# A change to a kernel

A Trainium2 kernel in Tile for eight cores. Each change is traced through the code before it is run; then its result is given, and at the end why.

## The inputs

From the reference program:

~~~python
kernel_name = 'mk_decoder_preln_d1_seqx_r4_b41b0b'
~~~

The reference program's inputs, by name, type and shape, before any split over the cores:

~~~text
x: bfloat16 [2, 512, 512]
ctx_2048: bfloat16 [2, 1024, 512]
L0_attn_Wq: bfloat16 [512, 512]
L0_attn_Wk: bfloat16 [512, 512]
L0_attn_Wv: bfloat16 [512, 512]
L0_attn_Wo: bfloat16 [512, 512]
L0_attn_gamma: bfloat16 [32]
L0_attn_beta: bfloat16 [32]
L0_xattn_Wq: bfloat16 [512, 512]
L0_xattn_bq: bfloat16 [512]
L0_xattn_Wkv: bfloat16 [512, 1024]
L0_xattn_bkv: bfloat16 [1024]
L0_xattn_Wp: bfloat16 [512, 512]
L0_xattn_bp: bfloat16 [512]
L0_ffn_gate_w: bfloat16 [8, 512]
L0_ffn_w1: bfloat16 [8, 352, 512]
L0_ffn_w2: bfloat16 [8, 352, 512]
L0_ffn_w3: bfloat16 [8, 512, 352]
L0_ffn_sw1: bfloat16 [704, 512]
L0_ffn_sw2: bfloat16 [704, 512]
L0_ffn_sw3: bfloat16 [512, 704]
~~~

## The kernel

This version passes the check below. Parts that the changes do not touch are left out, as marked.

~~~python
import math
import numpy as np
import ml_dtypes
import concourse.bass as bass
from concourse import mybir
F32 = mybir.dt.float32
# ... lines 7 to 12 stand in the diff
AX = mybir.AxisListType
ET = mybir.EngineType
GROUPS = [list(range(8))]
CORES = ("core_a", "core_b", "hbm")
LN255 = math.log(255.0)
QS = 1.0 / math.sqrt(32.0)
def input_shard_spec():
    return {
        "x": ("core_a", ("core_b", "hbm"), None),
        "ctx_2048": ("core_a", ("core_b", "hbm"), None),
        "L0_attn_Wq": (CORES, None),
        "L0_attn_Wk": (CORES, None),
        "L0_attn_Wv": (CORES, None),
        "L0_ffn_w1": (CORES, None, None),
        "L0_ffn_w2": (CORES, None, None),
        "L0_ffn_w3": (CORES, None, None),
    }
def _const_tables():
    p = np.arange(128)
    ident = np.eye(128)
    same = (p[:, None] // 32) == (p[None, :] // 32)
    cent = np.eye(128) - same / 32.0
    tri = (p[:, None] <= p[None, :]).astype(np.float64)
# ... lines 36 to 46 stand in the diff
    ctab, stab = _const_tables()
    cdram = nc.inline_tensor(ctab, name="ctab")
    sdram = nc.inline_tensor(stab, name="stab")
    def vcopy(out, in_):
        V.tensor_copy(out, in_)
    def scopy(out, in_):
        S.copy(out, in_)
    def exchange(cc, sem, out, in_, **pattern):
        inc = cc.remote_dma_broadcast_einops(out, in_, remote_sem=cc.sems[sem], **pattern)
        cc.wait_inc(cc.sems[sem], inc, acquire=[out])
    GATHER = dict(repeat="R p f -> S p R f")
    SWAP = dict(rearrange="R P S F -> S P R F")
    with (
        tc.sbuf_pool(name="w", bufs=1) as W,
        tc.sbuf_pool(name="wk", bufs=2) as K,
    ):
        lpool = tc.sbuf_pool(name="L", bufs=1)
        L = lpool.__enter__()
        xpool = tc.psum_pool(name="px", bufs=1)
        PX = xpool.__enter__()
        ppool = tc.psum_pool(name="p1", bufs=1)
        PS = ppool.__enter__()
        def pss(shape=(128, 2, 512), dt=F32):
            return PS.tile(list(shape), dt, name="s", tag="s", bufs=2)
        def psb(shape=(128, 512), dt=F32):
            return PS.tile(list(shape), dt, name="b", tag="b", bufs=3)
        def pst8():
            return psb((128, 8, 128), BF)
        def pso(shape=(128, 512)):
            return PX.tile(list(shape), F32, name="o", tag="o", bufs=1)
        def rstd(mv, n, name):
            rs = K.tile([128, n], F32, name=name, bufs=1)
            V.tensor_scalar(rs[:], mv, 1e-5, None, ALU.add)
            G.tensor_tensor(rs[:], rs[:], mhalf[:, 0:n], ALU.pow)
            return rs
        def ln_row(src, name):
            st = K.tile([128, 6], F32, name=name + "st", bufs=1)
            mv = K.tile([128, 2], F32, name=name + "mv", bufs=1)
# ... lines 85 to 102 stand in the diff
            replica_groups=GROUPS,
            shared_outs=[xnA[:], vamall[:], KT[:], VA[:], oA[:]],
            sems=5,
        )
        cc = col.__enter__()
        gb = W.tile([32, 2], BF, name="gb")
        S.dma_start(out=gb[:, 0:1], in_=ins["L0_attn_gamma"][:].unsqueeze(1))
        S.dma_start(out=gb[:, 1:2], in_=ins["L0_attn_beta"][:].unsqueeze(1))
        xown = W.tile([128, 512], BF, name="xown")
        D.dma_start(out=xown[:], in_=ins["x"][0])
        cons = W.tile([128, 516], BF, name="cons")
        S.dma_start(out=cons[:], in_=cdram[:, :])
        ident, cent, rep, bo = cons[:, 0:128], cons[:, 128:256], cons[:, 256:384], cons[:, 384:388]
        tri = cons[:, 388:516]
        w64 = L.tile([64, 3, 512], BF, name="w64")
        for i, n in enumerate(("L0_attn_Wq", "L0_attn_Wk", "L0_attn_Wv")):
            D.dma_start(out=w64[:, i, :], in_=ins[n][:, :])
        brow = W.tile([1, 2048], BF, name="brow")
        S.dma_start(out=brow[:, 0:1024], in_=ins["L0_xattn_bkv"][:].unsqueeze(0))
        cx = L.tile([128, 2, 512], BF, name="cx")
        D.dma_start(out=cx[:], in_=ins["ctx_2048"][0].rearrange("(a p) c -> p a c", p=128))
        wkv = L.tile([128, 4, 1024], BF, name="wkv")
# ... lines 125 to 135 stand in the diff
        ones = W.tile([1, 256], BF, name="ones")
        G.memset(ones[:], 1.0)
        wact = K.tile([1, 1], F32, name="wact", bufs=1)
        S.activation(wact[:], mhalf[0:1, 0:1], AF.Exp)
        wz = W.tile([128, 512], BF, name="wz")
        V.memset(wz[:], 0.0)
        def keep_warm(n, get):
            pw = get()
            for _ in range(n):
                P.matmul(pw[:], wz[:, 0:128], wz[:], start=True, stop=True)
        keep_warm(8, psb)
        mv, rs = ln_row(xown[:], "l1")
        pb = psb()
        P.matmul(pb[:, 0:2], rep[0:32, :], gb[:], start=True, stop=True)
        gcol = W.tile([128, 2], F32, name="gcol")
        bcol = W.tile([128, 1], BF, name="bcol")
        scopy(gcol[:], pb[:, 0:2])
        scopy(bcol[:], pb[:, 1:2])
        xn = L.tile([128, 512], BF, name="xn")
        V.tensor_scalar(xn[:], xown[:], mv[:, 0:1], rs[:], ALU.subtract, ALU.mult)
        ps = psb((128, 4, 128), BF)
        for i in range(4):
            P.transpose(ps[:, i, :], xn[:, i * 128 : (i + 1) * 128], ident)
        xnS = L.tile([128, 512], BF, name="xnS")
        vcopy(xnS[:], ps[:].rearrange("p a b -> p (a b)"))
# ... lines 161 to 168 stand in the diff
            t = pool.tile([128, 4, n], BF, name=name)
            eng.dma_start(out=t[:], in_=ins[name][:, :].rearrange("(a p) c -> p a c", p=128))
# ... lines 171 to 198 stand in the diff
        for i in range(8):
            P.transpose(ps[:, i, :], cx[:, i % 2, (i // 2) * 128 : (i // 2 + 1) * 128], ident)
        scopy(cxT[:].rearrange("p a (t b) -> p (a t) b", t=2), ps[:])
        wT = L.tile([128, 3, 4, 64], BF, name="wT")
        ps = pss()
        psv = ps[:].rearrange("p a (m c o) -> p (a m) c o", m=2, c=4)
        for m in range(3):
            for c in range(4):
                P.matmul(psv[:, m, c, :], w64[:, m, c * 128 : (c + 1) * 128], (cent if m < 2 else ident)[0:64, 0:64], start=True, stop=True)
        scopy(wT[:], psv[:, 0:3, :, :])
        pb = psb()
        P.matmul(pb[:, 0:1], cent, bcol[:], start=True, stop=True)
        betac = W.tile([128, 1], F32, name="betac")
        scopy(betac[:], pb[:, 0:1])
        kq = L.tile([128, 2, 512], BF, name="kq")
        kqi = L.tile([128, 2, 512], I16, name="kqi")
        am = K.tile([128, 2, 16], F32, name="am", bufs=1)
        iv = K.tile([128, 2, 16], F32, name="iv", bufs=1)
        pks = []
        for c in range(2):
            pk = psb()
            pks.append(pk[:].rearrange("p (h d) -> p h d", d=32))
            P.matmul(pk[:], ones[:, 0:128], brow[:, 0:512], start=True, stop=False)
            for a in range(4):
                P.matmul(pk[:], cxT[:, a, c * 128 : (c + 1) * 128], wkv[:, a, 0:512], start=False, stop=a == 3)
            V.tensor_reduce(am[:, c, :], pks[c], AX.X, ALU.max, apply_absolute_value=True)
        V.tensor_scalar(am[:], am[:], 1.0 / 127.0, 1e-8, ALU.mult, ALU.max)
        V.reciprocal(iv[:], am[:])
        for c in range(2):
            V.tensor_tensor(kqi[:, c, :].rearrange("p (h d) -> p h d", d=32), pks[c], iv[:, c, :].unsqueeze(2).to_broadcast([128, 16, 32]), ALU.mult)
        G.tensor_tensor(
            kq[:].rearrange("p c (h d) -> p (c h) d", d=32),
            kqi[:].rearrange("p c (h d) -> p (c h) d", d=32),
            am[:].rearrange("p a b -> p (a b)").unsqueeze(2).to_broadcast([128, 32, 32]),
            ALU.mult,
        )
        ps = pss()
        for m in range(2):
            for c in range(4):
                for b in range(2):
                    P.matmul(ps[64 * b : 64 * b + 64, m, :], wT[:, m, c, :], xnA[:, 4 * b : 4 * b + 4, c * 128 : (c + 1) * 128], start=c == 0, stop=c == 3)
        qkT = L.tile([128, 2, 512], BF, name="qkT")
        sq = L.tile([128, 2, 512], BF, name="sq")
        S.activation(qkT[:, 0, :], ps[:, 0, :], AF.Identity, bias=betac[:], scale=1.0)
        V.tensor_scalar(qkT[:, 1, :], ps[:, 1, :], betac[:], None, ALU.add)
        pvv = pso()
        for blk in range(8):
            for c in range(4):
                P.matmul(pvv[:, blk * 64 : blk * 64 + 64], xnA[:, blk, c * 128 : (c + 1) * 128], wT[:, 2, c, :], start=c == 0, stop=c == 3)
        aT = [L.tile([128, 4, n], BF, name=f"aT{t}") for t, n in enumerate((512, 384, 384))]
        aTs = [aT[0][:], aT[1][:], aT[2][:, :, 0:256], aT[2][:, :, 256:384]]
        psc = {}
        def scores(k):
            psc[k] = (pss(), pss())
            for t, c in (((0, 0),), ((1, 0),), ((2, 0), (3, 256)))[k]:
                n = 512 - 128 * t
                for bh in (0, 2, 1, 3):
                    r = slice(32 * bh, 32 * bh + 32)
                    P.matmul(psc[k][bh // 2][:, bh % 2, c : c + n], qkT[r, 1, t * 128 : (t + 1) * 128], qkT[r, 0, t * 128 : 512], start=True, stop=True)
        def square(k, i):
            n = 512 if k == 0 else 384
            S.activation(aT[k][:, 2 * i : 2 * i + 2, :], psc[k][i][:, :, 0:n], AF.Square)
        def causal(t):
            m = aTs[t][:, :, 0:128]
            V.tensor_tensor(m, m, tri.unsqueeze(1).to_broadcast([128, 4, 128]), ALU.mult)
# ... lines 264 to 272 left out
        for m in range(2):
            V.tensor_tensor(sq[:, m, :], qkT[:, m, :], qkT[:, m, :], ALU.mult)
        pv = psb()
        for m in range(2):
            for t in range(4):
                P.matmul(pv[:, 16 * m + 4 * t : 16 * m + 4 * t + 4], sq[:, m, t * 128 : (t + 1) * 128], bo, start=True, stop=True)
        ve = L.tile([128, 2, 4, 4], F32, name="ve")
        V.tensor_scalar(ve[:].rearrange("p a b c -> p (a b c)"), pv[:, 0:32], 1e-5, None, ALU.add)
        rkv = L.tile([128, 4, 4], F32, name="rkv")
        V.reciprocal(rkv[:], ve[:, 1, :, :])
        den0 = L.tile([128, 2, 4, 2], F32, name="den0")
        for b in range(2):
            V.tensor_scalar(den0[:, b], ve[:, 0, :, 2 * b : 2 * b + 2], 32e-5, None, ALU.mult)
        vx = L.tile([128, 4, 4, 33], BF, name="vx")
        for b in range(2):
            V.tensor_tensor(
                vx[:, :, 2 * b : 2 * b + 2, 0:32],
                pvv[:, 256 * b : 256 * b + 256].rearrange("p (t h d) -> p t h d", t=4, h=2),
                rkv[:, :, 2 * b : 2 * b + 2].unsqueeze(3).to_broadcast([128, 4, 2, 32]),
                ALU.mult,
            )
        vcopy(vx[:, :, :, 32:33], rkv[:].unsqueeze(3))
        vam = W.tile([128, 4], F32, name="vam")
        vT = L.tile([128, 4, 256], F32, name="vT")
        pvTs = []
        def values(half):
            pvT = psb((128, 2, 256))
            pvTs.append(pvT)
            for a in range(2):
                j = 2 * half + a
                P.matmul(pvT[:, a, :], brow[:, 512 + j * 128 : 640 + j * 128], ones[:], start=True, stop=False)
                for c in range(4):
                    P.matmul(pvT[:, a, :], wkv[:, c, 512 + j * 128 : 640 + j * 128], cxT[:, c, :], start=False, stop=c == 3)
            V.tensor_reduce(vam[:, 2 * half : 2 * half + 2], pvT[:], AX.X, ALU.max, apply_absolute_value=True)
        values(0)
        scores(1)
        square(1, 0)
        square(1, 1)
        causal(0)
        values(1)
        exchange(cc, 1, vamall[:], vam[:], **GATHER)
        scores(2)
        square(2, 0)
        square(2, 1)
        for half in range(2):
            S.copy(vT[:, 2 * half : 2 * half + 2, :], pvTs[half][:])
        causal(1)
        causal(2)
        causal(3)
        pav = pss()
        for tq in range(4):
            weighted(tq)
        o1 = L.tile([128, 2, 4, 2, 32], BF, name="o1")
        pov = pav[:, :, 0:264].rearrange("p a (x d) -> p a x d", d=33)
        den = K.tile([128, 2, 8], F32, name="den", bufs=1)
        V.tensor_tensor(den[:], pov[:, :, :, 32], den0[:].rearrange("p a t h -> p a (t h)"), ALU.add)
# ... lines 329 to 335 stand in the diff
        scopy(ksl[:].rearrange("p a (t b) -> p (a t) b", t=2), ps[:])
        exchange(cc, 2, KT[:].rearrange("p r a b -> p r (a b)"), ksl[:].rearrange("p a b -> p (a b)"), **GATHER)
        vs = K.tile([128, 4], F32, name="vs", bufs=1)
        vi = K.tile([128, 4], F32, name="vi", bufs=1)
        V.tensor_reduce(vs[:], vamall[:].rearrange("p r j -> p j r"), AX.X, ALU.max)
        V.tensor_scalar(vs[:], vs[:], 1.0 / 127.0, 1e-8, ALU.mult, ALU.max)
        V.reciprocal(vi[:], vs[:])
        vqi = L.tile([128, 4, 256], I16, name="vqi")
        vq = L.tile([128, 4, 256], BF, name="vq")
        for j in range(4):
# ... lines 346 to 382 stand in the diff
        scopy(vsl[:].rearrange("p c (j b) -> p (c j) b", j=4), ps[:])
        exchange(cc, 3, VA[:].rearrange("p r a b -> p r (a b)"), vsl[:].rearrange("p a b -> p (a b)"), **GATHER)
        col.__exit__(None, None, None)
        py = pso()
        P.matmul(py[:], ident, xown[:], start=True, stop=False)
        for j in range(4):
            P.matmul(py[:], o1T[:, j, :], woT[:, j, :], start=False, stop=j == 3)
        mv, rs = ln_row(py[:], "l2")
# ... lines 391 to 399 stand in the diff
            P.matmul(pq[:], xn2T[:, a, :], wq2[:, a, :], start=False, stop=a == 3)
        ffn_w3((scopy, scopy))
        pqv = pq[:].rearrange("p (h d) -> p h d", d=32)
        qam = K.tile([128, 16], F32, name="qam", bufs=1)
        qiv = K.tile([128, 16], F32, name="qiv", bufs=1)
        qqi = W.tile([128, 16, 32], I16, name="qqi")
        qn = W.tile([128, 16, 32], BF, name="qn")
        qzv = qz[:].rearrange("p (j g) q -> p j g q", g=4)
        V.tensor_reduce(qam[:], pqv, AX.X, ALU.max, apply_absolute_value=True)
        V.tensor_scalar(qam[:], qam[:], QS / 127.0, 1e-8, ALU.mult, ALU.max)
        V.reciprocal(qiv[:], qam[:])
        V.tensor_scalar(qiv[:], qiv[:], -QS, None, ALU.mult)
        def quantise(a, b, eng):
            V.tensor_tensor(qqi[:, a:b, :], pqv[:, a:b, :], qiv[:, a:b].unsqueeze(2).to_broadcast([128, b - a, 32]), ALU.mult)
            eng.tensor_tensor(qn[:, a:b, :], qqi[:, a:b, :], qam[:, a:b].unsqueeze(2).to_broadcast([128, b - a, 32]), ALU.mult)
        def spread(a, b, get):
            ps = get()
            for i in range(a // 4, b // 4):
                P.transpose(ps[:, i - a // 4, :], qn[:, 4 * i : 4 * i + 4, :].rearrange("p h d -> p (h d)"), ident)
            for g in range(4):
                r = slice(32 * g, 32 * g + 32)
                (vcopy if g < 2 else scopy)(qzv[r, a // 4 : b // 4, g, :], ps[r, 0 : (b - a) // 4, :])
        quantise(0, 4, V)
        spread(0, 4, pst8)
        quantise(4, 16, G)
        gT = W.tile([128, 4, 8], BF, name="gT")
        ps = pst8()
        for a in range(4):
            P.transpose(ps[:, a, 0:8], gwn[:, a * 128 : (a + 1) * 128], ident[0:8, 0:8])
        vcopy(gT[:], ps[:, 0:4, 0:8])
        ppool.__exit__(None, None, None)
# ... lines 431 to 444 stand in the diff
        PIECES = ((4, 2), (6, 2), (0, 4))
        SLOTS, FIRST = {2: 2, 4: 2}, 1
        sp, mn, es, rTs, pts, raws = {}, {}, {}, {}, {}, {}
        def st_S(h, x):
            if h > 15:
                return
            r0, n = PIECES[x]
            ps = PS.tile([128, n, 256], F32, name=f"S{n}", tag=f"S{n}", bufs=SLOTS[n])
            for u in range(n // 2):
                P.matmul(ps[:, 2 * u : 2 * u + 2, :], qz[:, h, :], KT[:, r0 + 2 * u : r0 + 2 * u + 2, h // 4, :], start=True, stop=True)
            sp[h, x] = ps
        def st_red(h, x):
            if h > 15:
                return
            prev = mn.get(h)
            mn[h] = K.tile([128, 1], F32, name="mn", bufs=8)
            junk = K.tile([128, PIECES[x][1] * 256], BF, name="junk", bufs=1)
            V.tensor_scalar(
                junk[:], sp[h, x][:].rearrange("p a b -> p (a b)"), LN255, 3.0e38 if prev is None else prev[:], ALU.add, ALU.min, accum_out=mn[h][:]
            )
        def st_exp(h, x):
            if h not in es:
                es[h] = K.tile([128, 8, 256], U8, name="e", bufs=3)
            r0, n = PIECES[x]
            S.activation(es[h][:, r0 : r0 + n, :].rearrange("p a b -> p (a b)"), sp[h, x][:].rearrange("p a b -> p (a b)"), AF.Exp, bias=mn[h][:], scale=-1.0, accum_out=acc[:, h, x : x + 1])
        def st_T(h, half):
            if h < 0:
                return
            pt = PS.tile([128, 4, 128], BF, name="t", tag="t", bufs=1)
            for i in range(4):
                P.transpose(pt[:, i, :], es[h][:, 4 * half + i, :].bitcast(BF), ident)
            pts[h, half] = pt
        def st_ev(h, half, copy):
            if h < 0:
                return
            raw = K.tile([128, 4, 128], U16, name="raw", bufs=3)
            copy(raw[:], pts[h, half][:].bitcast(U16))
            raws[h, half] = raw
        def st_un(h, half):
            if h < 0:
                return
            rT = K.tile([128, 4, 2, 128], BF, name="rT", bufs=3)
            G.tensor_copy(rT[:], raws[h, half][:].bitcast(U8).rearrange("p r (q b) -> p r b q", b=2))
            rTs[h, half] = rT
        def st_PV(h, half):
            if h < 0:
                return
            for i in range(8):
                P.matmul(po[:, h * 32 : h * 32 + 32], rTs[h, half][:, i // 2, i % 2, :], VA[:, 4 * half + i // 2, i % 2, h * 32 : h * 32 + 32], start=half == FIRST and i == 0, stop=half != FIRST and i == 7)
        for x in (2, 0, 1):
            st_S(0, x)
            st_red(0, x)
        st_S(1, 2)
        po = pso()
        for h in range(16):
            st_exp(h, 0)
            st_T(h - 1, 0)
            st_red(h + 1, 2)
            st_S(h + 1, 0)
            st_ev(h - 1, 0, vcopy)
            st_un(h - 1, 0)
            st_exp(h, 1)
            st_red(h + 1, 0)
            st_PV(h - 1, 1)
            st_S(h + 1, 1)
            st_T(h, 1)
            st_exp(h, 2)
            st_red(h + 1, 1)
            st_ev(h, 1, scopy)
            if h == 0:
                spread(4, 16, lambda: PS.tile([128, 4, 128], BF, name="t", tag="t", bufs=1))
            st_un(h, 1)
            st_S(h + 2, 2)
            st_PV(h - 1, 0)
        st_T(15, 0)
        st_ev(15, 0, vcopy)
        st_un(15, 0)
        st_PV(15, 1)
        st_PV(15, 0)
        rsum = K.tile([128, 16], F32, name="rsum", bufs=1)
        V.tensor_reduce(rsum[:], acc[:], AX.X, ALU.add)
        V.reciprocal(rsum[:], rsum[:])
        o2 = W.tile([128, 512], BF, name="o2")
        V.tensor_tensor(
            o2[:].rearrange("p (h d) -> p h d", d=32),
            po[:].rearrange("p (h d) -> p h d", d=32),
            rsum[:].unsqueeze(2).to_broadcast([128, 16, 32]),
            ALU.mult,
        )
        ppool.__exit__(None, None, None)
        xpool.__exit__(None, None, None)
        man.__exit__(None, None, None)
# ... lines 537 to 543 stand in the diff
            return PS.tile(list(shape), F32, name="o", tag="o", bufs=1)
        o2T = transpose4(o2[:], "o2T", vcopy, pst)
        py = pso()
        P.matmul(py[:], ones[:, 0:128], brow[:, 1536:2048], start=True, stop=False)
        for j in range(4):
            P.matmul(py[:], o2T[:, j, :], wp2[:, j, :], start=False, stop=j == 3)
        x2 = W.tile([128, 512], F32, name="x2")
        V.tensor_tensor(x2[:], py[:], x1[:], ALU.add)
        mv, rs = ln_row(x2[:], "l3")
        x3f = W.tile([128, 512], F32, name="x3f")
        xhl = W.tile([128, 2, 512], BF, name="xhl")
        V.tensor_scalar(xhl[:, 0, :], x2[:], mv[:, 0:1], rs[:], ALU.subtract, ALU.mult)
# ... lines 556 to 631 stand in the diff
~~~

## The check

Each version is built for the chip and then run in the instruction-level simulator with its race detector on. The run must end, and the outputs must be finite and agree with the reference within bounds. A version can fail by a data race, a semaphore race, a deadlock, NaN or inf, wrong values, a read of memory that it has not written, or a refusal by the build. The simulator fills memory that was never written with NaN and refuses most reads of bytes that still belong to an earlier tile. Tile gives a tile its slot at its first write; tiles of one tag take their slots in the order in which the code first writes them, while other ready work may be reordered; a deadlock over slots is found when the kernel is built. The race detector takes semaphore waits and drains, with what follows from them, as order. Queue order serves between TensorE's matmuls and transposes, except in the row-tile case below; on another engine it does not order a compute instruction's write after an earlier compute instruction's read, whatever the distance. It also counts as data races, when nothing orders them, two engines on one PSUM bank and 32-partition quadrant, reads included; two matmuls from different row tiles of one tiling mode into one bank and quadrant; and two Pool instructions in which different Q7 cores both read or both write the same 16 partitions, the cores being counted from each operand's start partition. A wait on an engine's compute instruction covers its earlier compute instructions. Most reads of SBUF or PSUM bytes last written under another tensor's name are refused, padding included.

## Change 1, to the kernel above

~~~diff
--- before.py
+++ after.py
@@ -7,6 +7,7 @@
 BF = mybir.dt.bfloat16
 U16 = mybir.dt.uint16
 U8 = mybir.dt.uint8
+I32 = mybir.dt.int32
 I16 = mybir.dt.int16
 AF = mybir.ActivationFunctionType
 ALU = mybir.AluOpType
@@ -36,11 +37,9 @@
     bo = ((p[:, None] // 32) == np.arange(4)[None, :]) / 32.0
     rep = np.zeros((128, 128))
     rep[:32] = np.arange(32)[:, None] == (p[None, :] % 32)
-    sel = np.zeros((8, 8, 128))
-    for e in range(8):
-        sel[e, e, :] = 1.0
+    slot = np.broadcast_to(np.arange(1, 129)[None, :], (128, 128))
     c = np.concatenate([ident, cent, rep, bo, tri], axis=1)
-    return c.astype(ml_dtypes.bfloat16), sel.reshape(8, 1024).astype(ml_dtypes.bfloat16)
+    return c.astype(ml_dtypes.bfloat16), slot.astype(ml_dtypes.bfloat16)
 def kernel(tc, ins, outs):
     nc = tc.nc
     V, S, P, G, D = nc.vector, nc.scalar, nc.tensor, nc.gpsimd, nc.sync
@@ -85,18 +84,18 @@
             V.bn_stats(st[:], src)
             V.bn_aggr(mv[:], st[:])
             return mv, rstd(mv[:, 1:2], 1, name + "rs")
-        def transpose4(src, name, copy, get):
+        def transpose4(src, name, copy, get, pool=W):
             ps = get()
             for i in range(4):
                 P.transpose(ps[:, i, :], src[:, i * 128 : (i + 1) * 128], ident)
-            o = W.tile([128, 4, 128], BF, name=name)
+            o = pool.tile([128, 4, 128], BF, name=name)
             copy(o[:], ps[:, 0:4, :])
             return o
         xnA = L.tile([128, 8, 512], BF, name="xnA")
         vamall = W.tile([128, 8, 4], F32, name="vamall")
         KT = W.tile([128, 8, 4, 256], BF, name="KT", tag="KT")
         VA = W.tile([128, 8, 2, 512], BF, name="VA", tag="VA")
-        oA = W.tile([128, 8, 64], BF, name="oA")
+        oA = L.tile([128, 8, 64], BF, name="oA")
         man = tc.manual_schedule(engines={ET.PE, ET.DVE, ET.Activation, ET.Pool, ET.SP})
         man.__enter__()
         col = tc.collective(
@@ -125,11 +124,12 @@
         wkvd = ins["L0_xattn_Wkv"][:, :].rearrange("(a p) c -> p a c", p=128)
         D.dma_start(out=wkv[:, :, 0:512], in_=wkvd[:, :, 0:512])
         pid = D.partition_id()
-        r32 = pid * 32
-        rx = (pid // 2) * 112 + 256
-        ch = (pid % 2) * 256
+        sh = (pid // 4) * 352
+        sc = (pid % 4) * 128
         mhalf = W.tile([128, 8], F32, name="mhalf")
         G.memset(mhalf[:], -0.5)
+        eul = W.tile([128, 8], F32, name="eul")
+        G.memset(eul[:], math.e)
         warm = W.tile([128, 1], F32, name="warm")
         G.tensor_tensor(warm[:], mhalf[:, 0:1], mhalf[:, 0:1], ALU.mult)
         G.tensor_tensor(warm[:], warm[:], mhalf[:, 0:1], ALU.pow)
@@ -161,8 +161,8 @@
         exchange(cc, 0, xnA[:], xnS[:], **GATHER)
         qz = W.tile([128, 16, 128], BF, name="qz")
         G.memset(qz[:], 0.0)
-        fsl = W.tile([128, 5312], BF, name="fsl")
-        G.memset(fsl[96:128, 5056:5312], 0.0)
+        fsl = W.tile([128, 5440], BF, name="fsl")
+        G.memset(fsl[96:128, 4800:5440], 0.0)
         gate = K.tile([1, 8], BF, name="gate", bufs=1)
         D.dma_start(out=gate[:], in_=xnS[0:1, 0:8])
         def load_w(name, n, eng, pool):
@@ -171,28 +171,24 @@
             return t
         D.dma_start(out=wkv[:, :, 512:1024], in_=wkvd[:, :, 512:1024])
         wo1n = load_w("L0_attn_Wo", 512, D, L)
-        wq2 = load_w("L0_xattn_Wq", 512, D, W)
+        wq2 = load_w("L0_xattn_Wq", 512, D, L)
         D.dma_start(out=brow[:, 1024:1536], in_=ins["L0_xattn_bq"][:].unsqueeze(0))
-        f1n = L.tile([128, 3, 512], BF, name="f1n")
-        f2n = L.tile([128, 3, 512], BF, name="f2n")
-        f3n = L.tile([128, 4, 384], BF, name="f3n")
-        f1x = L.tile([112, 256], BF, name="f1x")
-        f2x = L.tile([112, 256], BF, name="f2x")
-        f3x = L.tile([128, 2, 112], BF, name="f3x")
-        for t, tx, a, b in ((f1n, f1x, "L0_ffn_w1", "L0_ffn_sw1"), (f2n, f2x, "L0_ffn_w2", "L0_ffn_sw2")):
-            D.dma_start(out=t[:, 0:2, :], in_=ins[a][0, 0:256, :].rearrange("(a p) c -> p a c", p=128))
-            D.dma_start(out=t[0:96, 2, :], in_=ins[a][0, 256:352, :])
-            D.dma_start(out=t[96:128, 2, :], in_=ins[b][bass.ds(r32, 32), :])
-            D.dma_start(out=tx[:], in_=ins[b][bass.ds(rx, 112), bass.ds(ch, 256)])
-        D.dma_start(out=f3n[:, :, 0:352], in_=ins["L0_ffn_w3"][0].rearrange("(a p) c -> p a c", p=128))
-        D.dma_start(out=f3n[:, :, 352:384], in_=ins["L0_ffn_sw3"][:, bass.ds(r32, 32)].rearrange("(a p) c -> p a c", p=128))
-        D.dma_start(out=f3x[:], in_=ins["L0_ffn_sw3"][bass.ds(ch, 256), bass.ds(rx, 112)].rearrange("(a p) c -> p a c", p=128))
+        f1n = L.tile([128, 3, 640], BF, name="f1n")
+        f2n = L.tile([128, 3, 640], BF, name="f2n")
+        f3n = L.tile([128, 5, 352], BF, name="f3n")
+        for t, a, b in ((f1n, "L0_ffn_w1", "L0_ffn_sw1"), (f2n, "L0_ffn_w2", "L0_ffn_sw2")):
+            D.dma_start(out=t[:, 0:2, 0:512], in_=ins[a][0, 0:256, :].rearrange("(a p) c -> p a c", p=128))
+            D.dma_start(out=t[0:96, 2, 0:512], in_=ins[a][0, 256:352, :])
+            D.dma_start(out=t[:, 0:2, 512:640], in_=ins[b][bass.ds(sh, 256), bass.ds(sc, 128)].rearrange("(a p) c -> p a c", p=128))
+            D.dma_start(out=t[0:96, 2, 512:640], in_=ins[b][bass.ds(sh + 256, 96), bass.ds(sc, 128)])
+        D.dma_start(out=f3n[:, 0:4, :], in_=ins["L0_ffn_w3"][0].rearrange("(a p) c -> p a c", p=128))
+        D.dma_start(out=f3n[:, 4, :], in_=ins["L0_ffn_sw3"][bass.ds(sc, 128), bass.ds(sh, 352)])
         wp2 = load_w("L0_xattn_Wp", 512, D, W)
         D.dma_start(out=brow[:, 1536:2048], in_=ins["L0_xattn_bp"][:].unsqueeze(0))
         gwn = W.tile([8, 512], BF, name="gwn")
         D.dma_start(out=gwn[:], in_=ins["L0_ffn_gate_w"][:, :])
-        sel = W.tile([8, 8, 128], BF, name="sel")
-        D.dma_start(out=sel[:].rearrange("p a b -> p (a b)"), in_=sdram[:, :])
+        slot = W.tile([128, 128], BF, name="slot")
+        D.dma_start(out=slot[:], in_=sdram[:, :])
         V.tensor_scalar(w64[:, 0:2, :], w64[:, 0:2, :], gcol[0:64, 0:1], None, ALU.mult)
         cxT = L.tile([128, 4, 256], BF, name="cxT")
         ps = pst8()
@@ -329,7 +325,7 @@
         V.reciprocal(den[:], den[:])
         V.tensor_tensor(o1[:].rearrange("p b t h d -> p b (t h) d"), pov[:, :, :, 0:32], den[:].unsqueeze(3).to_broadcast([128, 2, 8, 32]), ALU.mult)
         exchange(cc, 4, oA[:], o1[:].rearrange("p b t h d -> p (b t) (h d)"), **SWAP)
-        ksl = W.tile([128, 4, 256], BF, name="ksl")
+        ksl = L.tile([128, 4, 256], BF, name="ksl")
         ps = pst8()
         for i in range(8):
             P.transpose(ps[:, i, :], kq[:, i % 2, (i // 2) * 128 : (i // 2 + 1) * 128], ident)
@@ -346,37 +342,39 @@
             V.tensor_scalar(vqi[:, j, :], vT[:, j, :], vi[:, j : j + 1], None, ALU.mult)
         for j in range(4):
             V.tensor_scalar(vq[:, j, :], vqi[:, j, :], vs[:, j : j + 1], None, ALU.mult)
-        woT = W.tile([128, 4, 512], BF, name="woT")
+        woT = L.tile([128, 4, 512], BF, name="woT")
         for half in range(2):
             ps = pst8()
             for i in range(8):
                 P.transpose(ps[:, i, :], wo1n[:, i % 4, (2 * half + i // 4) * 128 : (2 * half + i // 4 + 1) * 128], ident)
             scopy(woT[:, 2 * half : 2 * half + 2, :].rearrange("p a (t b) -> p (a t) b", t=4), ps[:])
+        ROWS = (128, 128, 96)
         def ffn_w12(m, copies):
-            src, srx = ((f1n, f1x), (f2n, f2x))[m]
+            src, o = (f1n, f2n)[m], 1760 * m
             for half in range(2):
-                ps = pst8()
-                for i in range(6):
-                    P.transpose(ps[:, i, :], src[:, i % 3, (2 * half + i // 3) * 128 : (2 * half + i // 3 + 1) * 128], ident)
-                P.transpose(ps[:, 6, 0:112], srx[:, half * 128 : (half + 1) * 128], ident[0:112, 0:112])
-                o = 1760 * m + 768 * half
-                copies[half](fsl[:, o : o + 768], ps[:, 0:6, :].rearrange("p a b -> p (a b)"))
-                o = 1760 * m + 1536 + 112 * half
-                copies[half](fsl[:, o : o + 112], ps[:, 6, 0:112])
+                ps = psb((128, 1024), BF)
+                n = 0
+                for a, i in [(2 * half + a, i) for a in range(2) for i in range(3)] + ([(4, 0)], [(4, 1), (4, 2)])[half]:
+                    w = ROWS[i]
+                    P.transpose(ps[:, n : n + w], src[0:w, i, a * 128 : (a + 1) * 128], ident[0:w, 0:w])
+                    n += w
+                copies[half](fsl[:, o : o + n], ps[:, 0:n])
+                o += n
         def ffn_w3(copies):
-            for half in range(2):
-                ps = pst8()
-                for i in range(6):
-                    j = 6 * half + i
-                    P.transpose(ps[:, i, :], f3n[:, j % 4, (j // 4) * 128 : (j // 4 + 1) * 128], ident)
-                P.transpose(ps[0:112, 6, :], f3x[:, half, :], ident)
-                o = 3520 + 768 * half
-                copies[half](fsl[:, o : o + 768], ps[:, 0:6, :].rearrange("p a b -> p (a b)"))
-                o = 5056 + 128 * half
-                copies[half](fsl[0:112, o : o + 128], ps[0:112, 6, :])
+            ps = psb((128, 1024), BF)
+            for j in range(8):
+                P.transpose(ps[:, j * 128 : (j + 1) * 128], f3n[:, j % 4, (j // 4) * 128 : (j // 4 + 1) * 128], ident)
+            copies[0](fsl[:, 3520:4544], ps[:])
+            ps = psb((128, 1024), BF)
+            for j in range(2):
+                P.transpose(ps[:, j * 128 : (j + 1) * 128], f3n[:, 4, j * 128 : (j + 1) * 128], ident)
+            for j in range(5):
+                P.transpose(ps[0:96, 256 + j * 128 : 384 + j * 128], f3n[:, j, 256:352], ident)
+            copies[1](fsl[:, 4544:4800], ps[:, 0:256])
+            copies[1](fsl[0:96, 4800:5440], ps[0:96, 256:896])
         ffn_w12(0, (scopy, scopy))
-        o1T = transpose4(oA[:].rearrange("p a b -> p (a b)"), "o1T", vcopy, pst8)
-        vsl = W.tile([128, 2, 512], BF, name="vsl")
+        o1T = transpose4(oA[:].rearrange("p a b -> p (a b)"), "o1T", vcopy, pst8, L)
+        vsl = L.tile([128, 2, 512], BF, name="vsl")
         ps = pst8()
         for i in range(8):
             P.transpose(ps[:, i, :], vq[:, i % 4, bass.ds(i // 4, 128, step=2)], ident)
@@ -391,9 +389,9 @@
         x1 = W.tile([128, 512], F32, name="x1")
         ffn_w12(1, (scopy, scopy))
         scopy(x1[:], py[:])
-        xn2 = W.tile([128, 512], BF, name="xn2")
+        xn2 = L.tile([128, 512], BF, name="xn2")
         V.tensor_scalar(xn2[:], py[:], mv[:, 0:1], rs[:], ALU.subtract, ALU.mult)
-        xn2T = transpose4(xn2[:], "xn2T", vcopy, pst8)
+        xn2T = transpose4(xn2[:], "xn2T", vcopy, pst8, L)
         pq = pso()
         P.matmul(pq[:], ones[:, 0:128], brow[:, 1024:1536], start=True, stop=False)
         for a in range(4):
@@ -431,14 +429,22 @@
         lpool.__exit__(None, None, None)
         fpool = tc.sbuf_pool(name="F", bufs=1)
         F = fpool.__enter__()
-        FA = F.tile([128, 8, 5312], BF, name="FA")
+        FA = F.tile([128, 8, 5440], BF, name="FA")
         with tc.collective(replica_groups=GROUPS, shared_outs=[FA[:]], sems=1) as cc:
             exchange(cc, 0, FA[:], fsl[:], **GATHER)
-        w12 = FA[:, :, 0:3520].rearrange("p r (m x) -> p r m x", m=2)
-        w12m = w12[:, :, :, 0:1536].rearrange("p r m (c i) -> p r m c i", c=4)
-        w12x = w12[:, :, :, 1536:1760].rearrange("p r m (c i) -> p r m c i", c=2)
-        w3m = FA[:, :, 3520:5056].rearrange("p r (i c) -> p r i c", i=3)
-        w3x = FA[0:112, :, 5056:5312]
+        W12OFF = (0, 352, 832, 1184)
+        def w12(e, m, a, i):
+            o = 1760 * m + W12OFF[a] + 128 * i
+            return FA[:, e, o : o + 128]
+        def w12s(g, m, a, i):
+            o = 1760 * m + (704, 1536, 1664)[i]
+            return FA[:, 4 * g + a, o : o + ROWS[i]]
+        def w3(e, i, a, b):
+            o = 3520 + 512 * i if i < 2 else 4800
+            return FA[0 : ROWS[i], e, o + a : o + b]
+        def w3s(g, i, a, b):
+            o = 4544 + 128 * i if i < 2 else 5312
+            return FA[0 : ROWS[i], 4 * g + a // 128 : 4 * g + b // 128, o : o + 128]
         ppool = tc.psum_pool(name="p2", bufs=1)
         PS = ppool.__enter__()
         acc = W.tile([128, 16, 3], F32, name="acc")
@@ -537,7 +543,7 @@
         ppool = tc.psum_pool(name="p3", bufs=1)
         PS = ppool.__enter__()
         def pss(shape=(128, 2, 512), dt=F32):
-            return PS.tile(list(shape), dt, name="s", tag="s", bufs=3)
+            return PS.tile(list(shape), dt, name="s", tag="s", bufs=2)
         def pst(shape=(128, 8, 128), dt=BF):
             return PS.tile(list(shape), dt, name="t", tag="t", bufs=1)
         def pso(shape=(128, 512)):
@@ -556,76 +562,140 @@
         V.tensor_scalar(x3f[:], x2[:], mv[:, 0:1], rs[:], ALU.subtract, ALU.mult)
         V.tensor_tensor(xhl[:, 1, :], x3f[:], xhl[:, 0, :], ALU.subtract)
         x3T = transpose4(xhl[:, 0, :], "x3T", vcopy, pst)
-        x3L = transpose4(xhl[:, 1, :], "x3L", scopy, pst)
-        pg = pso()
-        for i in range(8):
-            P.matmul(pg[:, 0:8], (x3T if i < 4 else x3L)[:, i % 4, :], gT[:, i % 4, :], start=i == 0, stop=i == 7)
-        m8 = K.tile([128, 8], F32, name="m8", bufs=1)
-        V.max(m8[:], pg[:, 0:8])
-        nm = K.tile([128, 1], F32, name="nm", bufs=1)
-        V.tensor_scalar(nm[:], m8[:, 0:1], -1.0, None, ALU.mult)
-        pe = K.tile([128, 8], F32, name="pe", bufs=1)
-        psm = K.tile([128, 1], F32, name="psm", bufs=1)
-        S.activation(pe[:], pg[:, 0:8], AF.Exp, bias=nm[:], scale=1.0, accum_out=psm[:])
-        V.reciprocal(psm[:], psm[:])
-        comb = K.tile([128, 8], F32, name="comb", bufs=1)
-        combh = K.tile([128, 8], BF, name="combh", bufs=1)
-        V.tensor_scalar(comb[:], pg[:, 0:8], m8[:, 1:2], psm[:], ALU.is_ge, ALU.mult)
-        V.tensor_tensor(combh[:], comb[:], pe[:], ALU.mult)
-        ps = pst()
-        P.transpose(ps[0:8, 0, :], combh[:], ident)
-        combT = K.tile([8, 128], BF, name="combT", bufs=1)
-        vcopy(combT[:], ps[0:8, 0, :])
-        combB = K.tile([128, 8, 128], BF, name="combB", bufs=1)
-        for half in range(2):
-            pcb = PS.tile([128, 4, 128], F32, name="t", tag="t", bufs=1)
-            for i in range(4):
-                P.matmul(pcb[:, i, :], sel[:, 4 * half + i, :], combT[:], start=True, stop=True)
-            scopy(combB[:, 4 * half : 4 * half + 4, :], pcb[:])
-        hs = {}
-        def ffn_h(e):
+        def shared_h(g, ph, m):
+            for i in range(3):
+                for a in range(4):
+                    P.matmul(ph[0 : ROWS[i], m, i * 128 : (i + 1) * 128], w12s(g, m, a, i), x3T[:, a, :], start=a == 0, stop=a == 3)
+        def gated(ph, name):
+            sl = K.tile([128, 3, 128], BF, name="sl", bufs=2)
+            hT = W.tile([128, 3, 128], BF, name=name)
+            for r, c in ((128, slice(0, 2)), (96, slice(2, 3))):
+                S.activation(sl[0:r, c, :], ph[0:r, 0, 0:384].rearrange("p (i t) -> p i t", i=3)[:, c, :], AF.Silu)
+                V.tensor_tensor(hT[0:r, c, :], sl[0:r, c, :], ph[0:r, 1, 0:384].rearrange("p (i t) -> p i t", i=3)[:, c, :], ALU.mult)
+            return hT
+        def route():
+            x3L = transpose4(xhl[:, 1, :], "x3L", scopy, pst)
+            pg = pso()
+            for i in range(8):
+                P.matmul(pg[:, 0:8], (x3T if i < 4 else x3L)[:, i % 4, :], gT[:, i % 4, :], start=i == 0, stop=i == 7)
+            return pg
+        def choose(pg):
+            m8 = K.tile([128, 8], F32, name="m8", bufs=1)
+            V.max(m8[:], pg[:, 0:8])
+            mask = K.tile([128, 8], BF, name="mask", bufs=1)
+            V.tensor_scalar(mask[:], pg[:, 0:8], m8[:, 1:2], None, ALU.is_ge)
+            lg = K.tile([128, 8], F32, name="lg", bufs=1)
+            V.tensor_scalar(lg[:], pg[:, 0:8], m8[:, 0:1], None, ALU.subtract)
+            return mask, lg
+        def place(mask):
+            pp = pst((128, 8), F32)
+            P.matmul(pp[:], tri, mask[:], start=True, stop=True)
+            posm = K.tile([128, 8], BF, name="posm", bufs=1)
+            V.tensor_tensor(posm[:], pp[:], mask[:], ALU.mult)
+            pc = pst((1, 8), F32)
+            P.matmul(pc[:], tri[:, 127:128], mask[:], start=True, stop=True)
+            cnt = K.tile([1, 1], I32, name="cnt", bufs=1)
+            V.tensor_reduce(cnt[:], pc[:], AX.X, ALU.max)
+            return posm, cnt
+        def weigh(mask, lg):
+            pe = K.tile([128, 8], F32, name="pe", bufs=1)
+            psm = K.tile([128, 1], F32, name="psm", bufs=1)
+            G.tensor_tensor(pe[:], eul[:], lg[:], ALU.pow)
+            V.tensor_reduce(psm[:], pe[:], AX.X, ALU.add)
+            V.reciprocal(psm[:], psm[:])
+            combh = K.tile([128, 8], BF, name="combh", bufs=1)
+            V.scalar_tensor_tensor(combh[:], pe[:], psm[:], mask[:], ALU.mult, ALU.mult)
+            return combh
+        def dispatch(k, posm):
+            oh = K.tile([128, 8, 64], BF, name="oh", bufs=2)
+            V.tensor_tensor(
+                oh[:], slot[:, 64 * k : 64 * k + 64].unsqueeze(1).to_broadcast([128, 8, 64]), posm[:].unsqueeze(2).to_broadcast([128, 8, 64]), ALU.is_equal
+            )
+            xg = W.tile([128, 4, 4, 128], BF, name="xg")
+            for p in range(4):
+                px = PS.tile([128, 4, 128], F32, name="u", tag="u", bufs=2)
+                for a in range(4):
+                    P.matmul(px[:, a, :], xhl[:, 0, a * 128 : (a + 1) * 128], oh[:, 2 * p : 2 * p + 2, :], start=True, stop=True)
+                (vcopy if p % 2 == 0 else scopy)(xg[:, p, :, :], px[:])
+            return oh, xg
+        def returns(oh, combh, name):
+            ohc = K.tile([128, 8, 64], BF, name="ohc", bufs=1)
+            V.tensor_tensor(ohc[:], oh[:], combh[:].unsqueeze(2).to_broadcast([128, 8, 64]), ALU.mult)
+            ps = PS.tile([128, 4, 128], BF, name="u", tag="u", bufs=2)
+            for p in range(4):
+                P.transpose(ps[:, p, :], ohc[:, 2 * p : 2 * p + 2, :].rearrange("p e s -> p (e s)"), ident)
+            ohT = W.tile([128, 4, 128], BF, name=name)
+            vcopy(ohT[:], ps[:])
+            return ohT
+        def expert_h(p, xg):
             ph = pss([128, 2, 512])
+            phv = ph[:, :, 0:384].rearrange("p m (i e s) -> p m i e s", i=3, e=2)
             for m in range(2):
-                for ic in range(3):
-                    for cc in range(4):
-                        P.matmul(ph[:, m, ic * 128 : (ic + 1) * 128], w12m[:, e, m, cc, ic * 128 : (ic + 1) * 128], x3T[:, cc, :], start=cc == 0, stop=cc == 3)
-            sl = K.tile([128, 384], BF, name="sl", bufs=2)
-            S.activation(sl[:], ph[:, 0, 0:384], AF.Silu)
-            hT = W.tile([128, 3, 128], BF, name=f"hT{e}")
-            V.tensor_tensor(hT[:].rearrange("p a b -> p (a b)"), sl[:], ph[:, 1, 0:384], ALU.mult)
-            V.tensor_tensor(hT[:, 0:2, :], hT[:, 0:2, :], combB[:, e, :].unsqueeze(1).to_broadcast([128, 2, 128]), ALU.mult)
-            V.tensor_tensor(hT[0:96, 2, :], hT[0:96, 2, :], combB[0:96, e, :], ALU.mult)
-            hs[e] = hT
-        def ffn_hx():
-            ph = pss([128, 2, 512])
-            for m in range(2):
-                for p in range(4):
-                    for cc in range(4):
-                        P.matmul(ph[0:112, m, p * 128 : (p + 1) * 128], w12x[:, 2 * p + cc // 2, m, cc % 2, :], x3T[:, cc, :], start=cc == 0, stop=cc == 3)
-            sl = K.tile([112, 512], BF, name="slx", bufs=1)
-            S.activation(sl[:], ph[0:112, 0, :], AF.Silu)
-            hT = W.tile([112, 4, 128], BF, name="hTx")
-            V.tensor_tensor(hT[:].rearrange("p a b -> p (a b)"), sl[:], ph[0:112, 1, :], ALU.mult)
-            hs["x"] = hT
+                for i in range(3):
+                    for e in range(2):
+                        for a in range(4):
+                            P.matmul(phv[:, m, i, e, :], w12(2 * p + e, m, a, i), xg[:, p, a, 64 * e : 64 * e + 64], start=a == 0, stop=a == 3)
+            return gated(ph, f"hT{p}")
+        def expert_y(p, hT, ranges, name="yS"):
+            yS = W.tile([128, 512], BF, name=f"{name}{p}")
+            for j, (a, b) in enumerate(ranges):
+                pu = PS.tile([128, b - a], F32, name="u", tag="u", bufs=2)
+                for i in range(3):
+                    for e in range(2):
+                        P.matmul(pu[64 * e : 64 * e + 64, :], hT[0 : ROWS[i], i, 64 * e : 64 * e + 64], w3(2 * p + e, i, a, b), start=i == 0, stop=i == 2)
+                (scopy if (p + j) % 2 == 0 else vcopy)(yS[:, a:b], pu[:])
+            return yS
+        HALVES = ((0, 256), (256, 512))
         oA2, oB2 = (W.tile([128, 8, 256], BF, name=f"oall{c}", tag=("KT", "VA")[c]) for c in range(2))
         x3 = W.tile([128, 2, 256], BF, name="x3")
-        def ffn_y(c):
-            py = pso((128, 256)) if c == 0 else PS.tile([128, 256], F32, name="t", tag="t", bufs=1)
-            for p in range(4):
-                P.matmul(py[:], hs["x"][:, p, :], w3x[:, 2 * p + c, :], start=p == 0, stop=False)
-            for e in range(8):
-                for ic in range(3):
-                    P.matmul(py[:], hs[e][:, ic, :], w3m[:, e, ic, c * 256 : (c + 1) * 256], start=False, stop=e == 7 and ic == 2)
-            V.tensor_tensor(x3[:, c, :], py[:], x2[:, c * 256 : (c + 1) * 256], ALU.add)
-            o = (oA2, oB2)[c]
-            exchange(cc, c, o[:], x3[:, c, :], **GATHER)
-            D.dma_start(out=outs[0][:, :, c * 256 : (c + 1) * 256].rearrange("b (t p) c -> p (b t) c", p=128), in_=o[:])
         with tc.manual_schedule(engines={ET.PE}):
-            ffn_hx()
-            for e in range(8):
-                ffn_h(e)
+            ph = [pss((128, 2, 512)) for _ in range(2)]
+            shared_h(0, ph[0], 0)
+            pg = route()
+            shared_h(0, ph[0], 1)
+            mask, lg = choose(pg)
+            shared_h(1, ph[1], 0)
+            posm, cnt = place(mask)
+            shared_h(1, ph[1], 1)
+            combh = weigh(mask, lg)
+            hsh = [gated(ph[g], f"hs{g}") for g in range(2)]
+            oh, xg = dispatch(0, posm)
+            hT = [expert_h(0, xg), expert_h(1, xg)]
+            ohT = returns(oh, combh, "ohT")
+            py = [pso((128, 256)), pst((128, 256), F32)]
+            for c, (a, b) in enumerate(HALVES):
+                for g in range(2):
+                    for i in range(3):
+                        P.matmul(py[c][:], hsh[g][0 : ROWS[i], i, :], w3s(g, i, a, b), start=g == 0 and i == 0, stop=False)
+            ys = [expert_y(0, hT[0], ((0, 512),))]
+            hT.append(expert_h(2, xg))
+            ys.append(expert_y(1, hT[1], ((0, 512),)))
+            hT.append(expert_h(3, xg))
+            ys.append(expert_y(2, hT[2], ((0, 512),)))
+            def back(p, c):
+                a, b = HALVES[c]
+                P.matmul(py[c][:], ohT[:, p, :], ys[p][:, a:b], start=False, stop=p == 3)
+            for p in range(2):
+                for c in range(2):
+                    back(p, c)
+            ys.append(expert_y(3, hT[3], HALVES))
+            over = nc.values_load(cnt[0:1, 0:1], min_val=0, max_val=128)
+            with tc.If(over > 64):
+                oh2, xg2 = dispatch(1, posm)
+                ohT2 = returns(oh2, combh, "ohT2")
+                for p in range(4):
+                    y2 = expert_y(p, expert_h(p, xg2), ((0, 512),), "yT")
+                    pu = PS.tile([128, 512], F32, name="u", tag="u", bufs=2)
+                    P.matmul(pu[:], ohT2[:, p, :], y2[:], start=True, stop=True)
+                    V.tensor_tensor(x2[:], x2[:], pu[:], ALU.add)
+            for c in range(2):
+                back(2, c)
             with tc.collective(replica_groups=GROUPS, shared_outs=[oA2[:], oB2[:]], sems=2) as cc:
-                ffn_y(0)
-                ffn_y(1)
+                for c, (a, b) in enumerate(HALVES):
+                    back(3, c)
+                    V.tensor_tensor(x3[:, c, :], py[c][:], x2[:, a:b], ALU.add)
+                    o = (oA2, oB2)[c]
+                    exchange(cc, c, o[:], x3[:, c, :], **GATHER)
+                    D.dma_start(out=outs[0][:, :, a:b].rearrange("b (t p) c -> p (b t) c", p=128), in_=o[:])
         ppool.__exit__(None, None, None)
         fpool.__exit__(None, None, None)
~~~

### Trace

1. The diff in order. I32 is added. `sel` becomes `slot` [128,128], every row 1..128. `transpose4` gains a pool. oA, ksl, woT, o1T, vsl, xn2, xn2T and wq2 move from W to L. Offsets become `sh`, `sc`, and `eul` is added. fsl and FA widen to 5440. f1n, f2n, f3n absorb the shared weights. `ffn_w12`/`ffn_w3` repack them, and FA is read by index functions. In p3, tag s goes from 3 to 2 slots and tag u takes 2. The dense FFN becomes a 64-slot dispatch with a `tc.If` for overflow.

2. Do the weight loads stay in bounds? `sh` is 0 or 352 and `sc` is 0, 128, 256 or 384. The old code reached row 3*112+256+112 = 704 and column 512. `sh + 256` plus 96 ends at 704, `sc` plus 128 ends at 512, and `ds(sh, 352)` ends at 704. For pid 7 all bounds are exact. Rows 96..127 of chunk 2 in f1n and f2n are never written, and `src[0:w, i, ...]` with w=96 never reads them.

3. Does the packing match the readers? In `ffn_w12` half 0 writes a=0 at 0, 128, 256 (352 wide), a=1 at 352..704, then the shared chunk 0 at 704..832. Half 1 starts at o=832: a=2 at 832, a=3 at 1184, shared chunk 1 at 1536, chunk 2 at 1664..1760. `W12OFF = (0, 352, 832, 1184)` and `(704, 1536, 1664)[i]` agree. The widest PSUM fill is 928 of 1024 bf16, one bank. All offsets are even, so each 2-byte transpose pair fills an aligned word.

4. `w12` always returns 128 columns, so for i=2 it reads 32 columns of the next chunk. For a=3 that is 1440..1568, written data. The extra results land in rows 96..127 of ph chunk 2, which `gated` skips through `(96, slice(2, 3))`.

5. `ffn_w3`: j=0..7 goes to 3520+512*(j//4)+128*(j%4), which is `3520 + 512 * i`. The shared pieces go to 4544 and 4672. The 96-row pieces go to 4800+128*j, so j=4 is at 5312, as `w3s` reads. Is fsl whole before the gather? Columns 0..4800 are written on all partitions, 4800..5440 on 0..95 by the copy and 96..127 by the memset. Nothing unwritten reaches FA.

6. Shared indexing: rank 4g+a holds hidden half g and column chunk a, since sh uses pid//4 and sc uses pid%4. `w12s` pairs FA rank 4g+a with `x3T[:, a, :]`. `w3s` takes ranks 4g+a//128 to 4g+b//128, two ranks by 128 columns for a 256-wide half. A 2-D output with a 3-D moving operand also occurs in the qkT matmuls, of equal count.

7. Are L tiles dead before `lpool.__exit__`? wq2 and xn2T are last read by the pq matmuls, woT and o1T by py, vsl and ksl by their exchanges, and oA by the o1T transposes. All precede the exit, and none is used in the head loop.

8. Space. L adds up to 60192 bytes of printed earlier tiles, 11200 for f1n to f3n and 15360 moved: 86752. FA is 8*5440*2 = 87040, against 84992 before. W loses 15360 moved and 1792 for sel/slot, gains 288 for fsl and eul, and trades 7168 of hT tiles for 18944 (six hidden tiles 4608, xg 4096, ohT and ohT2 2048, yS and yT 8192). That nets -5088. K is about level: oh 2048 and ohc 1024 replace slx 1024, combB 2048 and combT 256. The FA phase shrinks by about 3 KiB, and the L phase, with L below FA, lies no higher.

9. PSUM in p3: s 2*2 banks, t 1, o 1, u 2, eight in all. First writes on t: x3T, x3L, pp, pc, py[1]. pp needs the x3L copy, pc needs posm's read, py[1] needs cnt's read; each precedes in code and waits on nothing later on PE. On o: pg, then py[0] after `choose`. On s: ph0, ph1, then expert_h(0) after `gated(ph[0])`, and so on. On u: four px, the transposed ohc, then the pu tiles, each evacuated by a copy that depends only on itself. Is there a cycle? None is found.

10. Accumulation bits. The PSUM page of the Trainium skill says a first matmul clears its whole bank on the quadrants written. In `expert_h` each (m,i,e) group finishes before the next starts, so clearing bits leaves finished sums. In `expert_y` two groups are open at once, e=0 and e=1, but at partitions 0..63 and 64..127: separate quadrants. py[0] and py[1] each own a bank, start only at g=0, i=0 and stay open across the If, which writes only s and u banks. K of 96 or 128 always starts at partition 0, so no two row tiles meet.

11. Routing. `tri[p,q]` is p<=q, so pp is an inclusive count; times mask it gives 1..128 or 0. `slot` starts at 1, so 0 matches nothing. Up to 128 is exact in bf16. `dispatch(0)` compares 1..64 and `dispatch(1)` 65..128. px is [c, slots], with slots e*64+s for pair p, as `xg[:, p, a, 64 * e : ...]` reads. Column 127 of tri is all ones, so pc holds counts and cnt their maximum.

12. Weights: `pow(eul, lg)` with lg at most 0 lies in (0,1], the same softmax as before, and combh multiplies 1/sum and mask. Pool operands are all SBUF. The `scalar_tensor_tensor` inputs both start at partition 0. Is yS rounding to bf16 excessive? It adds relative errors near 2^-9 beside a residual in F32; bounds are not printed, but the size resembles other bf16 steps.

13. int32 output: `V.tensor_reduce(cnt[:], pc[:], AX.X, ALU.max)` uses a maximum, with counts exact in FP32; no accumulation rounds. `values_load` takes an int32 [1,1] in SBUF, range 0..128.

14. The If. xg2 takes xg's only slot, whose last reader `expert_h(3)` precedes; hT{p} were last read in `expert_y`, with p=3 also before. oh has two slots. `x2` is updated there and read later by `V.tensor_tensor(x3...)`; both are tracked tile accesses. No collective lies inside, so divergence between cores is harmless.

15. Partial hT: rows 96..127 of chunk 2 stay unwritten; readers use `hT[0 : ROWS[i], i, ...]` and `hsh[g][0 : ROWS[i], i, :]`, so no NaN is read. yS is written whole, in one piece or two halves, before `back`.

16. Final weighing: no fault is established. The riskiest new access is the 96-row hidden chunk, closed by `ROWS[i]` on both matmul operands; the conditional with open PSUM groups comes second, closed by separate banks. What remains is the builder's treatment of the runtime If and int32 reduction, and accuracy. The forecast is a pass.

Verdict before the run: it passes the check (chance of passing: 73 in 100).

### Result

The version passed the check.

## Why change 1 passed

A near version deadlocked:

~~~text
concourse.bass_interp.DeadlockException: Deadlock detected!
Tile t_2039 (needed by I-2009, BassTileConditionalBlock from kernel.py::683) is waiting for a slot of tag 't' (without tag= or offset=, a tile's tag is its name) of pool 'p3' (bufs=1); all of that tag's slots are held by t_1824.
If the tiles on a line above must be live at the same time, raise bufs= for their tag or give some of them another tag.
Core 0, ins I-2314, InstMatmult from kernel.py::677 deadlocked waiting for instruction I-2009, BassTileConditionalBlock from kernel.py::683 to start in instruction I-2314
[cut]
~~~

From that version to this one (the hunks that bear on the fault; 5 others are left out):

~~~diff
--- before.py
+++ after.py
@@ -619,11 +619,11 @@
                 (vcopy if p % 2 == 0 else scopy)(xg[:, p, :, :], px[:])
             return oh, xg
-        def returns(oh, combh):
+        def returns(oh, combh, name):
             ohc = K.tile([128, 8, 64], BF, name="ohc", bufs=1)
             V.tensor_tensor(ohc[:], oh[:], combh[:].unsqueeze(2).to_broadcast([128, 8, 64]), ALU.mult)
-            ps = pst((128, 4, 128))
+            ps = PS.tile([128, 4, 128], BF, name="u", tag="u", bufs=2)
             for p in range(4):
                 P.transpose(ps[:, p, :], ohc[:, 2 * p : 2 * p + 2, :].rearrange("p e s -> p (e s)"), ident)
-            ohT = W.tile([128, 4, 128], BF, name="ohT")
+            ohT = W.tile([128, 4, 128], BF, name=name)
             vcopy(ohT[:], ps[:])
             return ohT
@@ -637,6 +637,6 @@
                             P.matmul(phv[:, m, i, e, :], w12(2 * p + e, m, a, i), xg[:, p, a, 64 * e : 64 * e + 64], start=a == 0, stop=a == 3)
             return gated(ph, f"hT{p}")
-        def expert_y(p, hT, ranges):
-            yS = W.tile([128, 512], BF, name=f"yS{p}")
+        def expert_y(p, hT, ranges, name="yS"):
+            yS = W.tile([128, 512], BF, name=f"{name}{p}")
             for j, (a, b) in enumerate(ranges):
                 pu = PS.tile([128, b - a], F32, name="u", tag="u", bufs=2)
@@ -662,5 +662,5 @@
             oh, xg = dispatch(0, posm)
             hT = [expert_h(0, xg), expert_h(1, xg)]
-            ohT = returns(oh, combh)
+            ohT = returns(oh, combh, "ohT")
             py = [pso((128, 256)), pst((128, 256), F32)]
             for c, (a, b) in enumerate(HALVES):
@@ -683,7 +683,7 @@
             with tc.If(over > 64):
                 oh2, xg2 = dispatch(1, posm)
-                ohT2 = returns(oh2, combh)
+                ohT2 = returns(oh2, combh, "ohT2")
                 for p in range(4):
-                    y2 = expert_y(p, expert_h(p, xg2), ((0, 512),))
+                    y2 = expert_y(p, expert_h(p, xg2), ((0, 512),), "yT")
                     pu = PS.tile([128, 512], F32, name="u", tag="u", bufs=2)
                     P.matmul(pu[:], ohT2[:, p, :], y2[:], start=True, stop=True)
~~~

The likeliest place to break is `with tc.If(over > 64):`. Tile schedules such a block as one unit, a language rule, so here the slots for the tiles first written inside it must be free before it starts. Several tiles stay live across it: `py[0]`, `py[1]`, `ohT`, `ys[2]` and `ys[3]` are all read or written by the `back` calls for pairs 2 and 3 that follow.

In the near version `returns` took `ps = pst((128, 4, 128))`, tag `t` with `bufs=1`. `py[1]` comes from `pst((128, 256), F32)`, the same single slot. The message says the conditional block needs tag `t`, held by t_1824 (likely `py[1]`), while matmul I-2314 (likely the one in `back`) waits for the block to start. TensorE runs in written order under `manual_schedule(engines={ET.PE})`, so that matmul cannot go first and the slot never frees.

This version takes `tag="u", bufs=2`. Each `u` tile is read out by a VectorE or ScalarE instruction that needs nothing after the block.

Two more clashes of the same kind stood behind it, not run on their own. The near `ohT2` shared the name `ohT`, and the second `yS2` and `yS3` shared names with `ys[2]` and `ys[3]`. `"ohT2"` and `"yT"` separate them.

On a chip. No chip run of this version is shown, and a pass in the simulator leaves that open.

The trace in hindsight. The forecast was right. Step 10 decided it: both `py` stay open "across the If, which writes only s and u banks". Step 14 checked `xg`, `hT` and `oh` but not `ohT` or `yS`, which are live across the block; the separate names went unweighed.

Step 8 is false: "15360 moved" is 16384, so L is 87776, not "86752", and stands 736 bytes above FA's 87040, against "L below FA". W nets -6112, not "-5088", and the FA phase shrinks about 4 KiB, not "about 3 KiB".

Step 9 is false in "evacuated by a copy": the `pu` inside the block is read by `V.tensor_tensor(x2[:], x2[:], pu[:], ALU.add)`. Its lists of first writes also leave out the transposes for `o2T`, which come first on `t`, and the earlier `py` with `wp2`, which comes first on `o`.

The pass settles the doubts on space, the building of the runtime If, the int32 reduction and accuracy for the simulator; whether any core entered the block is not shown.

To carry over. When a Tile conditional block is added, list every tile still used after it and check that nothing first written inside takes that tile's tag or name unless every slot that the block's tiles need there is free.
